# A change to a kernel

A Trainium2 kernel in raw Bass. Each change is traced through the code before it is run; then its result is given, and at the end why.

## The inputs

From the reference program:

~~~python
kernel_name = 'mk_gnn_resnorm_d2_gnn_r8_48f0ff'
~~~

The reference program's inputs, by name, type and shape:

~~~text
x: float32 [6250, 128]
src: int32 [206250]
dst: int32 [206250]
edge_attr_64: float32 [206250, 64]
L0_gnn_W_pre: float32 [320, 128]
L0_gnn_b_pre: float32 [128]
L0_gnn_W_post1: float32 [1664, 128]
L0_gnn_b_post1: float32 [128]
L0_gnn_W_post2: float32 [128, 128]
L0_gnn_b_post2: float32 [128]
L1_gnn_gcn_w: float32 [128, 128]
L1_gnn_gcn_b: float32 [128]
L1_gnn_gat_w: float32 [128, 256]
L1_gnn_att_src: float32 [2, 128]
L1_gnn_att_dst: float32 [2, 128]
L1_gnn_gat_b: float32 [128]
L1_gnn_ln_gamma: float32 [128]
L1_gnn_ln_beta: float32 [128]
~~~

## The kernel

This version passes the check below. Parts that the changes do not touch are left out, as marked.

~~~python
from contextlib import ExitStack
import concourse.bass as bass
from concourse import mybir
F32 = mybir.dt.float32
BF16 = mybir.dt.bfloat16
F16 = mybir.dt.float16
I32 = mybir.dt.int32
ALU = mybir.AluOpType
ACT = mybir.ActivationFunctionType
ds = bass.ds
N = 6250
E = 206250
NP = 6400
NB = NP // 128
# ... lines 15 to 19 left out
W = 32
# ... lines 21 to 28 left out
WD = 6
DW = 30
DB = WD * DW
# ... lines 32 to 39 left out
KW = 64 + W
# ... lines 41 to 44 left out
    def at(self, n=0):
        return self.i + (self.o + n)
    def slot(self, m):
        return self.o % m
    def uses(self, m, n=0):
        return (self.i + (self.o + m * (1 + n))) // m
    def first(self, m):
        return isinstance(self.i, int) and self.i + self.o < m
def pipeline(eng, T, U, D, stages):
    for i in range(D):
        for lag, f in stages:
            if i >= lag:
                f(Entry(i // U * U, i % U - lag))
    with eng.bass.Fori(D, T, U, engines=bass.OrderedEngineSet([eng.engine])) as i:
        for k in range(U):
            for lag, f in stages:
                f(Entry(i, k - lag))
    for k in range(D):
        for lag, f in stages:
            if k < lag:
                f(Entry(T, k - lag))
# ... lines 66 to 76 left out
def build(nc, d, out, upto=99):
    with ExitStack() as top:
        def sem(name):
            return top.enter_context(nc.semaphore(name))
        def sbt(stack, name, shape, dt=F32):
            return stack.enter_context(nc.sbuf_tensor(name, shape, dt))
# ... lines 83 to 98 left out
        TAB = dram("TAB", [NP, 130])
        ADT = dram("ADT", [NP, 2])
# ... lines 101 to 105 left out
        ident = sbt(top, "ident", [128, 128])
# ... lines 107 to 110 left out
        onesb = sbt(top, "onesb", [128, 128], BF16)
# ... lines 112 to 115 left out
        with ExitStack() as ph:
# ... lines 117 to 163 left out
            def _(e):
                e.dma_start(wsd[:, 0, :], d["wpre"][0:128, :]).then_inc(p_in, 16)
                e.dma_start(wsd[:, 1, :], d["wpre"][128:256, :]).then_inc(p_in, 16)
                for k in range(2):
                    c = slice(k * NP // 2, (k + 1) * NP // 2)
# ... lines 169 to 180 left out
            def _(e):
                e.memset(ident[:, :], 0.0).then_inc(p_c, 1)
                e.wait_ge(p_c, 1)
                e.affine_select(out=ident[:, :], in_=ident[:, :], compare_op=ALU.not_equal, fill=1.0,
                                base=0, pattern=[[-1, 128]], channel_multiplier=1).then_inc(p_c, 1)
                e.memset(ones[:, :], 1.0).then_inc(p_c, 1)
                e.memset(onesb[:, :], 1.0).then_inc(p_c, 1)
                e.iota(iotaW[:, :], pattern=[[1, WB0]], base=0, channel_multiplier=0,
                       allow_small_or_imprecise_dtypes=True).then_inc(p_c, 1)
                e.iota(cols[:, 5:6], pattern=[[0, 1]], base=0, channel_multiplier=1,
                       allow_small_or_imprecise_dtypes=True).then_inc(p_c, 1)
                e.iota(iotaC[:, :], pattern=[[1, NPR]], base=0, channel_multiplier=0,
                       allow_small_or_imprecise_dtypes=True).then_inc(p_c, 1)
                e.iota(tcol[:, :], pattern=[[128, TJ]], base=0, channel_multiplier=1,
                       allow_small_or_imprecise_dtypes=True).then_inc(p_c, 1)
                e.iota(odd[:, :], pattern=[[0, 1]], base=0, channel_multiplier=1).then_inc(p_c, 1)
# ... lines 197 to 230 left out
            def _(e):
# ... lines 232 to 242 left out
                for b in range(NB):
# ... lines 244 to 247 left out
                    e.copy(stg[:, g % 2, b % 5, :], pw[b % 4][:, 0:256]).then_inc(p_ev, 1)
# ... lines 249 to 263 left out
            def _(e):
# ... lines 265 to 275 left out
                Q = lambda k: rows[0:1, k, 0:NPR]
# ... lines 277 to 345 left out
                    if g >= 1:
                        e.wait_ge(p_vo, 16 * g)
                    ch.sync()
                    src = mc[0:n, q, :, 0:4].rearrange("c p s -> c s p")
                    dst = mc[0:n, q, :, 4:8].rearrange("c p s -> c s p")
                    part = lambda a: a.rearrange("c (s p) -> c s p", s=4)
                    ch(e.tensor_scalar(part(hl[0:n, 0, :]), src, 7, None, ALU.arith_shift_right))
                    ch(e.tensor_scalar(part(hl[0:n, 1, :]), src, 127, None, ALU.bitwise_and))
                    ch.sync()
                    ch(e.scalar_tensor_tensor(part(vo[0:n, :, 0]), dst, float(NB), part(hl[0:n, 0, :]), ALU.mult, ALU.add))
                    ch(e.tensor_copy(vo[0:n, :, 1], hl[0:n, 1, :]))
                    ch.sync()
                    eq = hl[0:n, 0, :].rearrange("c (p s) -> c p s", s=4)
                    ch(e.tensor_tensor(eq, mc[0:n, q, :, 4:8], mc[0:n, q, :, 8:12], ALU.is_equal))
                    ch.sync()
                    ch(e.scalar_tensor_tensor(mc[0:n, q, :, 8:12], eq, -65536.0, mc[0:n, q, :, 4:8],
                                              ALU.mult, ALU.add))
                    ch.raises(p_v)
                for b in range(0, NB, 10):
                    e.wait_ge(p_mm, b + 10)
                    ch(e.memset(acc[:, 0, b * 128:(b + 10) * 128], 0.0))
                ch.sync()
                e.wait_ge(p_z, 1)
        if upto < 1:
            return
        phase_l0(nc, d, locals())
        if upto < 2:
            return
        phase_n1(nc, d, locals())
        if upto < 3:
            return
        with ExitStack() as mid:
            gw = sbt(mid, "gw", [128, 128])
            gwT = sbt(mid, "gwT", [128, 2, 128])
            at = sbt(mid, "at", [128, 2, 2])
            gb = sbt(mid, "gb", [128, 3, 128])
            phase_sum(nc, d, locals())
            phase_gcn(nc, d, locals())
        if upto < 5:
            return
        phase_gat(nc, d, locals())
        phase_n3(nc, d, locals(), out)
def wait(e, s, v):
    if not isinstance(v, int) or v > 0:
        e.wait_ge(s, v)
def keep(e, regs, j, b):
    e.reg_mov(regs[j.slot(len(regs))], b)
    return b
def kept(e, regs, j):
    return e.snap(regs[j.slot(len(regs))], min_val=0, max_val=N)
def wait_sync(e, s, v, pad):
    e.wait_ge(s, v)
    e.sem_inc(pad, 1)
def load_T(e, tb, k):
    return e.value_load(tb[0:1, TK + k:TK + k + 1], min_val=NCH - TLESS, max_val=TMAX - TLESS) + TLESS
def chunk_of(e, tb, j):
    return e.value_load(tb[0:1, ds(j.at(), 1)], min_val=0, max_val=NCH - 1)
def pair_of(e, tb, j):
    return e.value_load(tb[0:1, ds(j.at(), 1)], min_val=0, max_val=NCH - 2)
def wait_pair(e, s, j, n):
    if j.o % 2 == 0:
        e.wait_ge(s[j.slot(4) // 2], n * j.uses(4))
def base_of(e, tb, j):
    return e.value_load(tb[0:1, ds(j.at() + TMAX, 1)], min_val=0, max_val=N)
def phase_l0(nc, d, v):
    sbt, pst = v["sbt"], v["pst"]
    used = []
    def sem(name):
        used.append(nc.alloc_semaphore(name=name))
        return used[-1]
    acc, baseF, tb = v["acc"], v["baseF"], v["tb"]
    ident, iotaW, nid, onesb = v["ident"], v["iotaW"], v["nid"], v["onesb"]
    Atab, Btab, MM, MD, DF = v["Atab"], v["Btab"], v["MM"], v["MD"], v["DF"]
    with ExitStack() as ph:
        ms = sbt(ph, "ms", [128, 4, 4], I32)
        md = sbt(ph, "md", [128, 4, 8], I32)
        ZR = sbt(ph, "ZR", [128, 4, CH])
        WB = sbt(ph, "WB", [128, 4, 128])
        dstb = tb[:, :].bitcast(F32).rearrange("p (a n) -> p a n", a=4)
        mm2 = sbt(ph, "mm2", [128, 2, 2, 2 * CH], BF16)
# ... lines 426 to 435 stand in the diff
        BK = [pst(ph, f"BK{k}", [128, CH]) for k in range(2)]
        TT = pst(ph, "TT", [128, 512])
        S1v = TT[:, 0:6 * W].rearrange("p (a n) -> p a n", a=3)[:, :, 0:W]
        S2v = TT[:, 3 * W:7 * W].rearrange("p (a n) -> p a n", a=2)[:, :, 0:W]
        l_we = sem("l_we")
        l_ms = [sem(f"l_ms{k}") for k in range(2)]
        l_md = [sem(f"l_md{k}") for k in range(2)]
        l_in = [sem(f"l_in{k}") for k in range(2)]
        l_db = [sem(f"l_db{k}") for k in range(2)]
        l_m = [sem(f"l_m{k}") for k in range(2)]
        l_g = [v["sem"](f"l_g{k}") for k in range(4)]
        s_zr = sem("l_zr")
        s_oh = sem("l_oh")
        s_p1 = sem("l_p1")
        s_d2 = sem("l_d2")
        s_r = sem("l_r")
        s_a1 = sem("l_a1")
        s_p2 = sem("l_p2")
        s_p2t = sem("l_p2t")
        s_e1 = sem("l_e1")
        s_t1 = sem("l_t1")
        s_d3 = sem("l_d3")
        s_p3 = [sem(f"l_p3{a}") for a in range(2)]
        s_a2 = [sem(f"l_a2{a}") for a in range(2)]
        s_sq = sem("l_sq")
        s_p4 = sem("l_p4")
        s_e2 = sem("l_e2")
        s_d4a = sem("l_d4a")
        s_d4b = sem("l_d4b")
        s_i = sem("l_i")
        s_pool = v["s_pool"]
        s_pad = v["s_pad"]
        s_sync = v["s_sync"]
        blk = ph.enter_context(nc.Block())
        U, D = 4, 8
        @blk.sync
        def _(e):
            for k in range(4):
                e.dma_start(WB[0:64, k, :], d["wpre"][256:320, :]).then_inc(l_we, 16)
            T = load_T(e, tb, 0)
            regs = [e.alloc_register(f"l_chunk{k}") for k in range(4)]
            def loads(j):
                if j.o % 2:
                    return
                o = Entry(j.i, j.o + 1)
                c = keep(e, regs, j, pair_of(e, tb, j))
                bases = base_of(e, tb, j), base_of(e, tb, o)
                k, e0, done = j.slot(4), c * CH, j.at(-2)
                r = k // 2
                two = slice(k, k + 2)
                if not j.first(4):
                    wait_sync(e, l_g[k], 64 * j.uses(4, -1), s_sync)
                    wait_sync(e, l_g[k + 1], 64 * j.uses(4, -1), s_sync)
                e.dma_start(ms[:, two, :], d["meta"][ds(c, 2), :, 0:4].rearrange("a p s -> p a s")).then_inc(l_ms[r], 16)
                if not j.first(4):
                    wait_sync(e, s_p1, done, s_sync)
                e.dma_start(ZR[0:64, two, :].rearrange("p a n -> p (a n)"), d["eft"][:, ds(e0, 2 * CH)]).then_inc(l_in[r], 16)
                for h in range(2):
                    e.dma_start(WB[64:KW, k + h, :], Btab[ds(bases[h], W), :]).then_inc(l_in[r], 16)
                if not j.first(4):
                    wait_sync(e, s_zr, done, s_sync)
                e.dma_start(dstb[64:KW, two, :].rearrange("p a n -> p (a n)"),
                            DF[ds(e0, 2 * CH)].partition_broadcast(W)).then_inc(l_db[r], 16)
            def load_dst(j):
                if j.o % 2:
                    return
                k = j.slot(4)
                c = e.snap(regs[k], min_val=0, max_val=NCH - 2)
                if not j.first(4):
                    wait_sync(e, s_oh, j.at(-2), s_sync)
                e.dma_start(md[:, k:k + 2, :], MD[ds(c, 2), :, 4:12].rearrange("a p s -> p a s")).then_inc(l_md[k // 2], 16)
            pipeline(e, T, U, D, [(0, loads), (2, load_dst)])
        @blk.gpsimd
        def _(e):
            T = load_T(e, tb, 0)
            def gather(j):
                k = j.slot(4)
                wait_pair(e, l_ms, j, 16)
                if not j.first(4):
                    wait(e, s_d2, j.at(-3))
                e.sem_inc(s_pool, 1)
                for s in range(4):
                    e.indirect_dma_start(G[:, k, s, :], None, Atab,
                                         bass.IndirectOffsetOnAxis(ap=ms[:, k, s:s + 1], axis=0)).then_inc(l_g[k], 16)
            pipeline(e, T, U, D, [(0, gather)])
# ... lines 521 to 527 stand in the diff
                k = j.slot(4)
                wait_pair(e, l_db, j, 16)
                e.tensor_scalar(ZR[64:KW, k, :], dstb[64:KW, k, :], baseF[64:KW, ds(j.at(), 1)], nid[64:KW, 0:1],
                                ALU.subtract, ALU.is_equal).then_inc(s_zr, 1)
            def d2(j):
                wait(e, s_p1, j.at(1))
                wait(e, l_g[j.slot(4)], 64 * j.uses(4))
                e.tensor_tensor(EE[:, j.slot(4), 1, :], Z[j.slot(2)][:, :],
                                G[:, j.slot(4), :, :].rearrange("p s f -> p (s f)"), ALU.add).then_inc(s_d2, 1)
# ... lines 537 to 542 stand in the diff
                                       ALU.add, ALU.is_equal).then_inc(s_oh, 1)
            def d3(j):
                k, q = j.slot(4), j.slot(2)
                wait(e, s_p2t, j.at(1))
                wait_pair(e, l_m, j, 16)
                if not j.first(1):
                    wait(e, s_d3, j.at())
                e.tensor_tensor_scan(ST[:, q, 0, :], mm2[:, k // 2, 0, ds(k % 2 * CH, CH)], ET[q][:, :], ST[:, 1 - q, 0, CH - 1:CH],
                                     ALU.mult, ALU.max)
                e.tensor_tensor_scan(ST[:, q, 1, :], mm2[:, k // 2, 1, ds(k % 2 * CH, CH)], ET[q][:, :], ST[:, 1 - q, 1, CH - 1:CH],
                                     ALU.max, ALU.min).then_inc(s_d3, 1)
            regs = [e.alloc_register(f"l_base{k}") for k in range(4)]
            def base(j):
                keep(e, regs, j, base_of(e, tb, j))
            def d4(j, S, n, lo, turn, s_out):
                b = kept(e, regs, j)
                wait(e, s_t1, turn)
                if not j.first(1):
                    wait(e, s_out, j.at())
                a = acc[:, lo:lo + n, ds(b, W)]
                e.tensor_tensor(a, a, S, ALU.add).then_inc(s_out, 1)
            def d4a(j):
# ... lines 565 to 571 stand in the diff
            def a1(j):
                q = j.slot(4)
                wait(e, s_d2, j.at(1))
                e.activation(EE[:, q, 0, :], EE[:, q, 1, :], ACT.Relu).then_inc(s_r, 1)
# ... lines 576 to 584 stand in the diff
                c = pair_of(e, tb, j)
                r = j.slot(4) // 2
                if not j.first(4):
                    wait(e, s_d3, j.at(-2))
                    e.sem_inc(s_pad, 1)
                e.dma_start(mm2[:, r, :, :], MM[:, ds(c * CH, 2 * CH)].partition_broadcast(128)).then_inc(l_m[r], 16)
            def back(j, a):
                q = j.slot(2)
                wait(e, s_p3[a], j.at(1))
                e.copy(BS[:, q, a, :], BK[a][:, :]).then_inc(s_a2[a], 1)
            def a2a(j):
                back(j, 0)
            def a2b(j):
                back(j, 1)
            def e1(j):
# ... lines 600 to 613 stand in the diff
            e.wait_ge(s_i, 2)
            T = load_T(e, tb, 0)
            def p1(j):
                q, k = j.slot(2), j.slot(4)
                wait(e, s_zr, j.at(1))
                wait_pair(e, l_in, j, 48)
                if not j.first(2):
                    wait(e, s_d2, j.at(-1))
                for s in range(4):
                    mm = e.matmul(Z[q][:, s * 128:(s + 1) * 128], ZR[0:KW, k, s * 128:(s + 1) * 128], WB[0:KW, k, :],
                                  start=True, stop=True)
                mm.then_inc(s_p1, 1)
            def p2(j):
                q, k = j.slot(2), j.slot(4)
                wait(e, s_sq, j.at(1))
                for s in range(4):
                    mm = e.transpose(ET[q][:, s * 128:(s + 1) * 128], EE[:, k, 0, s * 128:(s + 1) * 128], ident[:, :])
# ... lines 631 to 642 stand in the diff
                wait(e, s_e2, j.at(-1))
# ... lines 644 to 663 stand in the diff
                    wait(e, s_d3, j.at(1))
                for s in range(4):
                    mm = e.transpose(BK[a][:, s * 128:(s + 1) * 128], ST[:, q, a, s * 128:(s + 1) * 128], ident[:, :])
                mm.then_inc(s_p3[a], 1)
            def p3a(j):
                p3(j, 0)
            def p3b(j):
                p3(j, 1)
            def p4(j):
# ... lines 673 to 682 stand in the diff
        if before is not None and i < n:
            before(i)
        for lag, f in stages:
            if 0 <= i - lag < n:
                f(i - lag)
def recycle(nc, used):
    with nc.Block() as blk:
        @blk.gpsimd
        def _(e):
            for s in used:
                e.sem_clear(s)
    for s in used:
        nc.release_semaphore(s)
def phase_n1(nc, d, v):
    sbt, pst = v["sbt"], v["pst"]
    used = []
    def sem(name):
        used.append(nc.alloc_semaphore(name=name))
        return used[-1]
    acc, ident, ones, dinv = v["acc"], v["ident"], v["ones"], v["dinv"]
    iotaW, nid, RPD = v["iotaW"], v["nid"], v["RPD"]
    X1D, XS, DQ, DEG = v["X1D"], v["XS"], v["DQ"], v["DEG"]
    NG = len(GROUPS)
    with ExitStack() as ph:
        w1 = sbt(ph, "w1", [128, 13, 128])
        w2 = sbt(ph, "w2", [128, 128])
        b1 = sbt(ph, "b1", [128, 1])
        b2 = sbt(ph, "b2", [128, 1])
        xt = sbt(ph, "xt", [128, 3, 512])
        mean = sbt(ph, "mean", [128, 2, 512])
        std = sbt(ph, "std", [128, 2, 512])
        dq = sbt(ph, "dq", [128, 3, 3, 512])
        nm = sbt(ph, "nm", [NB, 4, 128])
        nt = sbt(ph, "nt", [NB, 4, 128])
        tmp = sbt(ph, "tmp1", [128, 4, 512])
        hh = sbt(ph, "hh", [128, 2, 512])
        xb = sbt(ph, "xb", [128, 2, 512])
        rr = sbt(ph, "rr", [128, 2, 512])
        x1 = sbt(ph, "x1", [128, 2, 4, 128])
        tri = sbt(ph, "tri", [NB, NB])
        inc = sbt(ph, "inc", [NB, 128])
        rp = sbt(ph, "rp", [NB, 128])
        c2 = sbt(ph, "c2", [NB, 2])
        bn = sbt(ph, "bn1", [128, 4, 6])
        mv = sbt(ph, "mv1", [128, 2, 4, 2])
        vd = sbt(ph, "vd1", [128, 2, 4])
        PP = [pst(ph, f"PP{k}", [128, 512]) for k in range(3)]
        PY = pst(ph, "PY", [128, 512])
        TR = [pst(ph, f"TR{k}", [128, 512]) for k in range(2)]
        XT = pst(ph, "XT", [128, 512])
        DG = pst(ph, "DG", [128, 512])
        P1 = [PP[1], DG]
        n_w = sem("n_w")
        n_x = [sem(f"n_x{k}") for k in range(3)]
        n_dq = sem("n_dq")
        n_q = [sem(f"n_q{k}") for k in range(3)]
        s_dg = sem("n_dg")
        s_d1 = sem("n_d1")
        s_lg = sem("n_lg")
        s_nm = sem("n_nm")
        s_tq = sem("n_tq")
        s_dv = sem("n_dv")
        n_o = [sem(f"n_o{k}") for k in range(2)]
        s_var = sem("n_var")
        s_sq = sem("n_sq")
        s_a2 = sem("n_a2")
        s_b = sem("n_b")
        s_d = sem("n_d")
        s_h = sem("n_h")
        s_y = sem("n_y")
        s_e = sem("n_e")
        s_r = sem("n_r")
        s_f1 = sem("n_f1")
        s_rs = sem("n_rs")
        s_f2 = sem("n_f2")
        s_s = sem("n_s")
        s_k = sem("n_k")
        s_v = sem("n_v")
        s_su = sem("n_su")
        s_ba = sem("n_ba")
# ... lines 763 to 765 left out
        def cols(g):
            o, n = GROUPS[g]
            return slice(o, o + n), n, n // 128
# ... lines 769 to 908 left out
        def _(e):
# ... lines 910 to 933 left out
            def k(g):
                c, n, _ = cols(g)
                e.wait_ge(s_s, g + 1)
                e.copy(acc[:, 1, c], XT[:, 0:n]).then_inc(s_k, 1)
            steps(NG, [(2, h), (4, rs), (6, k), (0, roots)])
        @blk.tensor
        def _(e):
            e.wait_ge(s_dv, 1)
            e.transpose(DG[:, 0:NB], nm[:, 3, :], ident[0:NB, 0:NB]).then_inc(s_tq, 1)
# ... lines 943 to 951 left out
            def r(g):
# ... lines 953 to 957 left out
                for b in range(nb):
                    mm = e.transpose(TR[q][:, b * 128:(b + 1) * 128], rr[:, q, b * 128:(b + 1) * 128], ident[:, :])
                mm.then_inc(s_r, 1)
            def s(g):
# ... lines 962 to 965 left out
                for b in range(nb):
                    o = c.start + b * 128
                    mm = e.transpose(XT[:, b * 128:(b + 1) * 128], acc[:, 0, o:o + 128], ident[:, :])
                mm.then_inc(s_s, 1)
            def b(g):
# ... lines 971 to 979 left out
                for p, t in ((1, P1[q]), (2, PP[2]), (0, PP[0])):
# ... lines 981 to 984 left out
                    for k in range(4):
                        mm = e.matmul(t[:, 0:n], w1[:, 1 + 4 * p + k, :], agg[k],
                                      start=(p > 0 and k == 0), stop=(k == 3))
                mm.then_inc(s_b, 1)
            steps(NG, [(3, y), (4, r), (6, s), (1, b)])
    recycle(nc, used)
def phase_sum(nc, d, v):
    sbt, pst = v["sbt"], v["pst"]
# ... lines 993 to 996 left out
    acc, ident, iotaW = v["acc"], v["ident"], v["iotaW"]
    XS, RPD, VL, WTD, tb, baseF = v["XS"], v["RPD"], v["VL"], v["WTD"], v["tb"], v["baseF"]
    s_sync, s_pool = v["s_sync"], v["s_pool"]
    with ExitStack() as ph:
# ... lines 1001 to 1016 left out
        oh = sbt(ph, "ohc", [128, 4, 4, W])
        CP = [pst(ph, f"CP{k}", [128, 512]) for k in range(2)]
        OT = [pst(ph, f"OT{k}", [128, 512]) for k in range(2)]
        S = [pst(ph, f"Sc{k}", [128, 512]) for k in range(2)]
        TV = [pst(ph, f"TV{k}", [128, 512]) for k in range(2)]
        rest = acc[:, 2:5, :].rearrange("p a n -> p (a n)")
        C = [rest[:, k * NB * DB:(k + 1) * NB * DB].rearrange("p (h n) -> p h n", h=NB) for k in range(2)]
        before = rest[:, NB * DB:NB * DB + 4 * NR * RUN]
# ... lines 1025 to 1096 left out
        def _(e):
            e.iota(iotaD[:, :], pattern=[[1, WD * NB]], base=0, channel_multiplier=0,
                   allow_small_or_imprecise_dtypes=True).then_inc(s_io, 1)
            e.iota(iotaR[:, :], pattern=[[1, RUN]], base=0, channel_multiplier=0,
                   allow_small_or_imprecise_dtypes=True).then_inc(s_io, 1)
            e.iota(wb[:, :], pattern=[[128, NR]], base=0, channel_multiplier=1,
# ... lines 1103 to 1126 left out
        def _(e):
# ... lines 1128 to 1184 left out
            def onehot(x):
# ... lines 1186 to 1189 left out
                e.scalar_tensor_tensor(oh[:, k, :, :], iotaW[:, 0:W].unsqueeze(1).to_broadcast([128, 4, W]),
# ... lines 1191 to 1231 left out
        def _(e):
            e.sem_inc(s_ev, 2)
            for g in range(NR):
                e.wait_ge(s_vt, g + 1)
                for c in range(2):
                    e.copy(VA[:, c, :, g * 128:(g + 1) * 128],
                           TV[g % 2][:, c * 256:(c + 1) * 256].rearrange("p (t w) -> p t w", t=2)).then_inc(s_va, 1)
            def block(w0, k0, b, es):
                if b:
                    wait(e, s_ap, w0 // DW + 1)
                for j in range(DW):
                    w, q = w0 + j, (k0 + j) % 2
                    wait(e, s_pm, w + 1)
                    e.copy(C[b % 2][:, :, j * WD:(j + 1) * WD],
# ... lines 1246 to 1248 left out
        def _(e):
# ... lines 1250 to 1252 left out
            def apply(k, lo, hi):
                for h in range(lo, hi):
                    mm = e.matmul(OT[k][:, 0:DB], acc[:, 0, h * 128:(h + 1) * 128], C[k][:, h, :],
                                  start=(h == 0), stop=(h == NB - 1))
                if hi == NB:
                    mm.then_inc(s_ap, 1)
            def gathered(x):
# ... lines 1260 to 1264 left out
                for s in range(4):
                    m = e.matmul(S[q][:, 0:W], G[:, k, s, :], oh[:, k, s, :], start=(s == 0), stop=(s == 3))
# ... lines 1267 to 1270 left out
            def block(w0, k0, b, es):
                for j in range(DW):
# ... lines 1273 to 1275 left out
                    for t in range(2):
                        mm = e.matmul(CP[q][:, 0:WD * NB], O1[:, k, t, :], O2[:, k, t, :], start=(t == 0), stop=(t == 1))
                    mm.then_inc(s_pm, 1)
# ... lines 1279 to 1287 left out
            for g in range(NR):
# ... lines 1289 to 1292 left out
                for t in range(2):
                    e.transpose(TV[g % 2][:, t * 128:(t + 1) * 128], vm[:, g, t * 128:(t + 1) * 128], ident[:, :])
                    mm = e.transpose(TV[g % 2][:, 256 + t * 128:256 + (t + 1) * 128],
                                     R[:, g, t * RUN + 1:(t + 1) * RUN:2], ident[:, :])
                mm.then_inc(s_vt, 1)
# ... lines 1298 to 1305 left out
def phase_gcn(nc, d, v):
    sem, sbt, pst = v["sem"], v["sbt"], v["pst"]
    acc, ident, ones, dinv = v["acc"], v["ident"], v["ones"], v["dinv"]
    TAB, ADT = v["TAB"], v["ADT"]
    NG = len(GROUPS)
    with ExitStack() as ph:
        gw, gwT, at, gb, w = v["gw"], v["gwT"], v["at"], v["gb"], v["l_gw"]
# ... lines 1313 to 1321 left out
        Q = [pst(ph, f"Q{k}", [128, 512]) for k in range(2)]
        HT = pst(ph, "HT", [128, 512])
        AB = pst(ph, "AB", [128, 512])
        LR = [pst(ph, f"LR{k}", [128, 512]) for k in range(2)]
        PV = AB[:, 500:504]
# ... lines 1327 to 1342 left out
        def cols(g):
            o, n = GROUPS[g]
            return slice(o, o + n), n, n // 128
# ... lines 1346 to 1350 left out
        def _(e):
            e.wait_ge(w, 112)
            def score_vectors():
                for h in range(2):
                    for k in range(2):
                        mm = e.matmul(PV[:, 2 * k + h:2 * k + h + 1], gwT[:, h, :], at[:, k, h:h + 1], start=True, stop=True)
                mm.then_inc(s_pv, 1)
            def q(g):
# ... lines 1359 to 1361 left out
                for b in range(nb):
                    mm = e.matmul(Q[g % 2][:, b * 128:(b + 1) * 128], acc[:, 1, c.start + b * 128:c.start + (b + 1) * 128],
                                  gw[:, :], start=True, stop=True)
                mm.then_inc(s_q, 1)
            def t(g):
# ... lines 1367 to 1370 left out
                for b in range(nb):
                    mm = e.transpose(HT[:, b * 128:(b + 1) * 128], ts[:, g % 4, b, 0:128], ident[:, :])
                mm.then_inc(s_t, 1)
            def a(g):
# ... lines 1375 to 1382 left out
                for h in range(2):
                    mm = e.matmul(LR[h][0:1, 0:n], vv[:, 2, h:h + 1], acc[:, 1, c], start=True, stop=True)
                mm.then_inc(s_ab, 1)
# ... lines 1386 to 1441 left out
            def first(g):
                f1(g)
                if g == 0:
                    e.wait_ge(s_pv, 1)
                    ch(e.tensor_copy(vv[:, 0:2, :].rearrange("p k h -> p (k h)"), PV[:, :]))
                    ch.sync()
                    ch(e.tensor_tensor(vv[:, 2, :], vv[:, 0, :], vv[:, 1, :], ALU.add))
                    ch.raises(s_vv)
            steps(NG, [(1, f2), (0, first), (3, gg)])
        @blk.scalar
        def _(e):
# ... lines 1453 to 1463 left out
            def c1(g):
                c, n, nb = cols(g)
                e.wait_ge(s_t, g + 1)
                for h in range(2):
                    i = e.copy(acc[:, 1 + h, c], HT[:, 0:n])
# ... lines 1469 to 1486 left out
def phase_gat(nc, d, v):
    sem, sbt, pst = v["sem"], v["sbt"], v["pst"]
    acc, baseF, tb, iotaW = v["acc"], v["baseF"], v["tb"], v["iotaW"]
    ident, ones, TAB, ADT = v["ident"], v["ones"], v["TAB"], v["ADT"]
    with ExitStack() as ph:
# ... lines 1492 to 1521 left out
        s_t1 = sem("g_t1")
# ... lines 1523 to 1525 left out
        s_a1 = sem("g_a1")
# ... lines 1527 to 1541 left out
        s_i = sem("g_i")
# ... lines 1543 to 1545 left out
        U, D = 8, 8
        @blk.sync
        def _(e):
            T = load_T(e, tb, 1)
            def load(j):
# ... lines 1551 to 1553 left out
                if not j.first(8):
                    wait_sync(e, l_g[k], before[0], s_sync)
                    for s in (s_nq, s_a1, s_lt0):
# ... lines 1557 to 1559 left out
            pipeline(e, T, U, D, [(0, load)])
        @blk.gpsimd
        def _(e):
            T = load_T(e, tb, 1)
# ... lines 1564 to 1572 left out
            pipeline(e, T, U, D, [(0, gather)])
        @blk.vector
        def _(e):
            e.memset(zw[:, :], 0.0).then_inc(s_i, 1)
            e.memset(zm[:, :], 0.0).then_inc(s_i, 1)
            e.memset(neg[:, :], -1.0).then_inc(s_i, 1)
            e.tensor_tensor(i2[:, :], ident[:, 0:2 * W], ident[:, 2 * W:4 * W], ALU.add).then_inc(s_i, 1)
            T = load_T(e, tb, 1)
            base = {}
            regs = [e.alloc_register(f"g_base{k}") for k in range(8)]
            L = lambda b: acc[0:1, 3:5, ds(b, W)]
            UD = lambda b: ((slice(0, 128), acc[:, 1:3, ds(b, W)], 0), (slice(32, 33), acc[32:33, 3:5, ds(b, W)], 4 * W))
# ... lines 1585 to 1599 left out
            def masked(j):
# ... lines 1601 to 1603 left out
                if not j.first(2):
                    wait(e, s_t1, j.at(-1))
# ... lines 1606 to 1610 left out
            def highest(j):
                q = j.slot(2)
                wait(e, s_t1, j.at(1))
# ... lines 1614 to 1625 left out
            def new_max(j):
                q = j.slot(2)
                base[0] = keep(e, regs, j, base_of(e, tb, j))
# ... lines 1629 to 1634 left out
                e.tensor_tensor(lr[:, q, :].rearrange("p (n h) -> p h n", h=2), L(base[0]),
# ... lines 1636 to 1639 left out
            def step_max(j):
# ... lines 1641 to 1644 left out
                e.tensor_tensor(df[:, q, :].rearrange("p (n h) -> p h n", h=2), L(base[0]),
                                ln[:, q, 0, :].rearrange("p (n h) -> p h n", h=2), ALU.subtract).then_inc(s_df, 1)
            def leak(j):
                q = j.slot(2)
                wait(e, s_a1, j.at(1))
                e.scalar_tensor_tensor(TE[:, q, :], TE[:, q, :], 0.2, TE[:, q, :], ALU.mult, ALU.max).then_inc(s_lk, 1)
            def rescale(j):
                base[1] = kept(e, regs, j)
# ... lines 1653 to 1655 left out
                for p, a, o in UD(base[1]):
                    i = e.tensor_tensor(a, a, sr(j, p, 2 * W), ALU.mult)
                i.then_inc(s_u1, 1)
            def add(j):
                wait(e, s_u1, j.at(1))
                for p, a, o in UD(base[1]):
                    i = e.tensor_tensor(a, a, sr(j, p, o), ALU.add)
                i.then_inc(s_u, 1)
            pipeline(e, T, U, D, [(7, rescale), (3, new_max), (1, window), (3, step_max), (7, add),
                                  (2, highest), (1, outside), (2, score), (1, masked), (2, leak_score), (3, leak)])
        @blk.scalar
        def _(e):
            T = load_T(e, tb, 1)
            def a1(j):
# ... lines 1670 to 1674 left out
                e.activation(TE[:, q, :], MT[q][:, 0:256], ACT.Identity, bias=ad[:, k, 0:1]).then_inc(s_a1, 1)
# ... lines 1676 to 1680 left out
            def keep_max(j):
                b = base_of(e, tb, j)
                wait(e, s_df, j.at(1))
                e.copy(acc[0:1, 3:5, ds(b, W)], ln[:, j.slot(2), 0, :].rearrange("p (n h) -> p h n", h=2)).then_inc(s_st, 1)
            def a3(j):
                q = j.slot(2)
                wait(e, s_t3, j.at(1))
                e.copy(nl[:, q, :], NL[:, 0:1]).then_inc(s_nl, 1)
# ... lines 1689 to 1696 left out
            def a4(j):
# ... lines 1698 to 1701 left out
                e.copy(P[:, q, :], PT[q][:, 0:256]).then_inc(s_p, 1)
            pipeline(e, T, U, D, [(5, a4), (4, a3), (3, a2), (3, keep_max), (2, a1)])
        @blk.tensor
        def _(e):
            e.wait_ge(s_i, 4)
            T = load_T(e, tb, 1)
# ... lines 1708 to 1710 left out
            def t1(j):
                q = j.slot(2)
                wait(e, s_m, j.at(1))
                if not j.first(2):
                    wait(e, s_a1, j.at(-1))
                warm(MT[q], 2)
                for s in range(2):
                    m = e.transpose(MT[q][:, s * 128:(s + 1) * 128],
                                    M[:, q, 2 * s:2 * s + 2, :, :].rearrange("p s n h -> p (s n h)"), ident[:, :])
                m.then_inc(s_t1, 1)
            def t2(j):
# ... lines 1722 to 1724 left out
                e.transpose(LT[0:1, 0:4 * W], lt[:, j.slot(2), 2:3], ident[:, :]).then_inc(s_t2, 1)
# ... lines 1726 to 1731 left out
            def t4(j):
# ... lines 1733 to 1737 left out
                for s in range(2):
                    m = e.transpose(PT[q][:, s * 128:(s + 1) * 128], EX[:, q, s * 128:(s + 1) * 128], ident[:, :])
# ... lines 1740 to 1754 left out
            pipeline(e, T, U, D, [(6, t5), (4, t4), (3, t3), (2, t2), (1, t1)])
def phase_n3(nc, d, v, out):
    sem, sbt, pst = v["sem"], v["sbt"], v["pst"]
    acc, ident, X1D = v["acc"], v["ident"], v["X1D"]
    NG, NB, R = len(GROUPS), NP // 128, 3
    with ExitStack() as ph:
# ... lines 1761 to 1795 left out
        def cols(g):
            o, n = GROUPS[g]
            return slice(o, o + n), n, n // 128
# ... lines 1799 to 1827 left out
        def _(e):
            e.wait_ge(s_den, 32)
            e.transpose(DN[:, 0:2 * NB], dt[:, :], ident[0:2 * NB, 0:2 * NB]).then_inc(s_td, 1)
            e.wait_ge(w, 64)
            def mm(g):
# ... lines 1833 to 1837 left out
                for b in range(nb):
                    cc = slice(c.start + b * 128, c.start + (b + 1) * 128)
# ... lines 1840 to 1843 left out
            steps(NG, [(0, mm)])
# ... lines 1845 to 1946 left out
def lay_out(x, src, dst, edge_attr_64, np):
# ... lines 1948 to 1953 left out
    a = {
        "xT": np.concatenate([np.asarray(x).T, np.zeros((128, NP - N), np.float32)], axis=1),
        "lin": lin,
        "meta": np.concatenate([chunks(x).transpose(0, 2, 1) for x in (src, dst, lin[2:])], axis=2),
        "eft": np.concatenate([np.asarray(edge_attr_64).T, np.zeros((64, pad), np.float32)], axis=1),
    }
    return a
def arrays_of(np, i):
# ... lines 1962 to 1972 left out
    a["gatwT"] = g("L1_gnn_gat_w").T
    a["atts"] = g("L1_gnn_att_src").T
    a["attd"] = g("L1_gnn_att_dst").T
# ... lines 1976 to 1993 left out
~~~

## The check

Each version is built for the chip and then run in the instruction-level simulator with its race detector on. The run must end, and the outputs must be finite and agree with the reference within bounds. A version can fail by a data race, a semaphore race, a deadlock, NaN or inf, wrong values, a read of memory that it has not written, or a refusal by the build. The simulator fills memory that was never written with NaN and refuses most reads of bytes that still belong to an earlier tile.

## Change 1, to the kernel above

~~~diff
--- before.py
+++ after.py
@@ -426,10 +426,10 @@
         G = sbt(ph, "G", [128, 4, 4, 128])
         EE = sbt(ph, "EE", [128, 4, 2, CH])
         oh = sbt(ph, "oh", [128, 4, 8, W])
-        ohb = sbt(ph, "ohb", [128, 2, 4, W], BF16)
+        ohb = sbt(ph, "ohb", [128, 4, 4, W], BF16)
         ST = sbt(ph, "ST", [128, 2, 2, CH])
         BS = sbt(ph, "BS", [128, 2, 2, CH])
-        SN = sbt(ph, "SN", [128, 2, 128])
+        SN = sbt(ph, "SN", [128, 2, 2, 128])
         Z = [pst(ph, f"Z{k}", [128, CH]) for k in range(2)]
         ET = [pst(ph, f"ET{k}", [128, CH]) for k in range(2)]
         SS = pst(ph, "SS", [128, 512])
@@ -521,7 +521,7 @@
         @blk.vector
         def _(e):
             e.memset(ST[:, :, :, :], 0.0).then_inc(s_i, 1)
-            e.memset(SN[:, :, :], 0.0).then_inc(s_i, 1)
+            e.memset(SN[:, :, :, :], 0.0).then_inc(s_i, 1)
             e.wait_ge(s_i, 2)
             T = load_T(e, tb, 0)
             def d1(j):
@@ -537,6 +537,8 @@
             def hot(j):
                 k = j.slot(4)
                 wait_pair(e, l_md, j, 16)
+                if not j.first(4):
+                    wait(e, s_p4, j.at(-3))
                 e.scalar_tensor_tensor(oh[:, k, :, :], iotaW[:, 0:W].unsqueeze(1).to_broadcast([128, 8, W]),
                                        baseF[:, ds(j.at(), 1)],
                                        md[:, k, :].unsqueeze(2).to_broadcast([128, 8, W]),
@@ -565,7 +567,7 @@
                 d4(j, S1v, 3, 0, j.at(1), s_d4a)
             def d4b(j):
                 d4(j, S2v, 2, 3, j.at(3), s_d4b)
-            pipeline(e, T, U, D, [(4, base), (2, d2), (0, d1), (3, hot), (4, d3), (4, d4a), (6, d4b)])
+            pipeline(e, T, U, D, [(4, base), (2, d2), (0, d1), (3, hot), (4, d3), (5, d4a), (7, d4b)])
         @blk.scalar
         def _(e):
             T = load_T(e, tb, 0)
@@ -576,9 +578,9 @@
                 wait(e, s_r, j.at(1))
                 e.activation(EE[:, q, 1, :], EE[:, q, 0, :], ACT.Square).then_inc(s_sq, 1)
             def half(j):
-                q = j.slot(2)
+                k = j.slot(4)
                 wait(e, s_oh, j.at(1))
-                e.copy(ohb[:, q, :, :], oh[:, j.slot(4), 0:4, :]).then_inc(s_a1, 1)
+                e.copy(ohb[:, k, :, :], oh[:, k, 0:4, :]).then_inc(s_a1, 1)
             def masks(j):
                 if j.o % 2:
                     return
@@ -600,14 +602,16 @@
                 wait(e, s_p2, j.at(1))
                 if j.first(1):
                     e.wait_ge(s_i, 2)
-                else:
-                    wait(e, s_t1, j.at())
-                e.copy(SN[0:W, :, :], SS[0:W, 0:256].rearrange("p (a n) -> p a n", a=2)).then_inc(s_e1, 1)
+                if not j.first(2):
+                    wait(e, s_t1, j.at(-1))
+                q = j.slot(2)
+                e.copy(SN[0:W, q, :, :], SS[0:W, q * 256:(q + 1) * 256].rearrange("p (a n) -> p a n", a=2)).then_inc(s_e1, 1)
             def e2(j):
                 wait(e, s_p4, j.at(1))
-                wait(e, s_t1, j.at(2))
-                e.copy(SN[W:2 * W, :, :], SS[W:2 * W, 0:256].rearrange("p (a n) -> p a n", a=2)).then_inc(s_e2, 1)
-            pipeline(e, T, U, D, [(4, e1), (2, a1), (2, masks), (6, e2), (5, a2a), (5, a2b), (3, half)])
+                wait(e, s_t1, j.at(1))
+                q = j.slot(2)
+                e.copy(SN[W:2 * W, q, :, :], SS[W:2 * W, q * 256:(q + 1) * 256].rearrange("p (a n) -> p a n", a=2)).then_inc(s_e2, 1)
+            pipeline(e, T, U, D, [(5, e1), (2, a1), (2, masks), (6, e2), (5, a2a), (5, a2b), (3, half)])
         @blk.tensor
         def _(e):
             e.wait_ge(l_we, 64)
@@ -631,12 +635,12 @@
                 mm.then_inc(s_p2t, 1)
                 wait(e, s_oh, j.at(1))
                 for s in range(4):
-                    mm = e.matmul(SS[0:W, 0:256], oh[:, k, s, :], EE[:, k, :, s * 128:(s + 1) * 128],
+                    mm = e.matmul(SS[0:W, q * 256:(q + 1) * 256], oh[:, k, s, :], EE[:, k, :, s * 128:(s + 1) * 128],
                                   start=(s == 0), stop=(s == 3))
                 mm.then_inc(s_p2, 1)
-            def halves():
+            def halves(j):
                 for a in range(2):
-                    t = e.transpose(TT[:, (1 + a) * 2 * W:(3 + a) * 2 * W], SN[:, a, :], ident[:, :])
+                    t = e.transpose(TT[:, (1 + a) * 2 * W:(3 + a) * 2 * W], SN[:, j.slot(2), a, :], ident[:, :])
                 return t
             def turn(j):
                 wait(e, s_e1, j.at(1))
@@ -644,20 +648,19 @@
                 if not j.first(1):
                     wait(e, s_d4a, j.at())
                 wait(e, s_d4b, j.at(-2))
-                return halves()
+                return halves(j)
             def t1(j):
-                q = j.slot(2)
                 turn(j)
                 wait(e, s_a1, j.at(1))
                 for s in range(4):
-                    mm = e.matmul(TT[:, 0:W], onesb[:, :], ohb[:, q, s, :], start=(s == 0), stop=(s == 3))
+                    mm = e.matmul(TT[:, 0:W], onesb[:, :], ohb[:, j.slot(4), s, :], start=(s == 0), stop=(s == 3))
                 mm.then_inc(s_t1, 1)
             def t2(j):
                 if j.o >= -2:
                     wait(e, s_e2, j.at(1))
                     wait(e, s_d4a, T)
                     wait(e, s_d4b, j.at())
-                    halves().then_inc(s_t1, 1)
+                    halves(j).then_inc(s_t1, 1)
             def p3(j, a):
                 q = j.slot(2)
                 if a == 0:
@@ -673,10 +676,10 @@
                 q, k = j.slot(2), j.slot(4)
                 wait(e, s_a2[1], j.at(1))
                 for s in range(4):
-                    mm = e.matmul(SS[W:2 * W, 0:256], oh[:, k, 4 + s, :], BS[:, q, :, s * 128:(s + 1) * 128],
+                    mm = e.matmul(SS[W:2 * W, q * 256:(q + 1) * 256], oh[:, k, 4 + s, :], BS[:, q, :, s * 128:(s + 1) * 128],
                                   start=(s == 0), stop=(s == 3))
                 mm.then_inc(s_p4, 1)
-            pipeline(e, T, U, D, [(6, p4), (5, p3a), (5, p3b), (1, p1), (4, t1), (6, t2), (3, p2)])
+            pipeline(e, T, U, D, [(6, p4), (5, p3a), (5, p3b), (1, p1), (5, t1), (7, t2), (3, p2)])
     recycle(nc, used)
 def steps(n, stages, before=None):
     for i in range(n + max(lag for lag, _ in stages)):
~~~

### Trace

1. The diff, in order.
- `ohb` goes from 2 to 4 slots (+512 bytes per partition). `SN` gains a two-slot axis (+1024 bytes). The `SN` memset becomes 4-D.
- `hot` gains a wait on `s_p4`.
- Vector lags: `d4a` 4 to 5, `d4b` 6 to 7.
- `half` writes `ohb` slot `j.slot(4)`.
- `e1` and `e2` use `SN` slot q and `SS` columns `q*256:(q+1)*256`. Their waits on `s_t1` change. `e1` lag goes 4 to 5.
- `p2` and `p4` write `SS` columns by q. `halves(j)` reads `SN` slot q. `t1` reads `ohb` by slot 4. `t1` lag goes 4 to 5, `t2` 6 to 7.

2. `SN` initialisation and shapes. The memset covers `[128, 2, 2, 128]`, so rows 64 to 127 of both slots hold zeros before `halves` transposes all 128 partitions. `e1` on its first entry waits `s_i` 2. `SS` is `[128, 512]` fp32, exactly one 2 KiB bank, so columns 0:256 and 256:512 fit. No operand changes engine or dtype.

3. Does the S2 half pair with the right chunk? `t1(j)` transposes slot j%2, holding S1 of j in rows 0:32 and S2 of j-2 in rows 32:64. Both have the same parity, so the slot agrees. `turn` waits `s_e2` at j-1, which is `e2(j-2)`. `d4b(j)` waits `s_t1` at j+3, which is `t1(j+2)`, the turn carrying S2 of j. The values are consistent.

4. `SN` reuse. `e1(j)` waits `s_t1` at j-1, so `t1(j-2)`, the last reader of that slot, is done; for j=2 that is count 1, `t1(0)`. `e2(j)` waits `s_t1` at j+1, so `t1(j)` has read the old rows 32:64. Both close on their printed waits.

5. `ohb` reuse. `half(j)` runs in scalar trip j+3 and overwrites what `t1(j-4)` reads. It has no wait of its own on `s_t1`. Earlier in the same trip come `e1(j-2)`, which waits `s_t1` at j-3, and `e2(j-3)`, which waits at j-2. For j=4, `e2(1)` waits for 2. Closed.

6. `oh` reuse. `hot(j)` waits `s_p4` at j-3, thus `p4(j-4)`. `p2(j-4)` is earlier on the TensorE, where matmuls complete in order. `p4(j-4)` itself waits `s_a2[1]` at j-3, raised by `a2b(j-4)` after `half(j-4)` on the FIFO ScalarE. Every old reader is covered.

7. Base registers. `base` keeps j at lag 4 and `d4b` reads at lag 7. At trip i, `base` writes slot (i-4)%4 = i%4, and `d4b` reads (i-7)%4 = (i+1)%4, overwritten only in trip i+1. Four registers suffice.

8. Cycles among the new waits? At trip i, `t1(i-5)` needs `e1(i-5)` from the start of scalar trip i, which needs `p2(i-5)` from PE trip i-2 and `t1(i-7)` from i-2. `e2(i-6)` needs `p4(i-6)`, first in PE trip i, and `t1(i-6)` from i-1. `hot(i-3)` needs `p4(i-7)` from i-1. `t1(i-5)` also needs `d4a(i-6)` and `d4b(i-8)`, both from vector trip i-1. No cycle.

9. Tail. `t2` has lag 7, so o runs -7 to -1 in the epilogue, and `j.o >= -2` selects T-2 and T-1. The Fori body has o from -7 to -4, so it never fires there. `s_t1` reaches T+2, and the last `d4b` (j = T-1) waits T+2. D = 8 exceeds every lag.

10. `BK` and `BS`. `p3a(j)` overwrites `BK[0]` in PE trip j+5, after `p4(j-1)`, which waits `s_a2[1]` at j; `a2a(j-1)` precedes `a2b(j-1)`. `a2a(j)` overwrites `BS` after `e2(j-1)` waited on `p4(j-1)`. Unaffected by the new lags.

11. `SS`, same columns. `p2(j)` reuses the half that `e1(j-2)` reads. In PE trip j+3, `t1(j-2)` precedes `p2(j)` and waits `s_e1` at j-1, meaning `e1(j-2)` is done. Same bytes are ordered. The new group's `start=True` clears bits over the whole bank in its quadrant, but not data, and each four-matmul group is issued without another between, so no sum is lost.

12. `SS`, the other columns. What orders `p2(j)` against `e1(j-1)`? Take j = 9.
- `p2(9)`, PE trip 12, writes `SS[0:32, 256:512]`. Its waits are `s_sq` 10 and `s_oh` 10. Ahead of it stand `t1(7)`, which waits `s_e1` 8, and `p4(6)`.
- `e1(8)`, scalar trip 13, reads `SS[0:32, 0:256]`. It waits `s_p2` 9, which is `p2(8)`, and `s_t1` 7, which is `t1(6)`.
- `s_sq` 10 comes from `a1(9)` in scalar trip 11, before `e1(8)`, so it proves nothing about `e1(8)`.
- Other scalar work ahead of `e1(8)` in trip 12 includes `e2(6)` (waits `s_p4` 7 and `s_t1` 7) and `a2b(7)` (waits `s_p3`); all of these PE instructions precede `p2(9)`. `half(9)`, also there, waits only on `s_oh`.

So neither waits on the other. The ScalarE read and the TensorE write touch one bank and one quadrant, partitions 0 to 31, at disjoint columns. The Trainium skill's PSUM page says that such a pair collides whatever the columns, raises `PSUM_COLLISION` and can return wrong data.

13. Did the earlier code close that pair? With `t1` at lag 4, PE trip j+3 ran `t1(j-1)`, which waits `s_e1` at j, before `p2(j)`. The lag move to 5 removed that order. The older overlap of `p4` with `e1` lies in different quadrants (rows 32:64 against 0:32), which the same page allows.

14. `p4(j)` against `e2(j-1)`, rows 32:64: `p4(j)` waits `s_a2[1]` at j+1, raised by `a2b(j)` in scalar trip j+5, after `e2(j-1)` in the same trip. Ordered. Only the `p2`/`e1` pair is open.

15. Weighing. Values, counts, slot reuse and the tail all hold, and no deadlock appears. The one fault is the unordered pair `p2(j)` and `e1(j-1)` in bank `SS`, quadrant 0, recurring each trip from j = 1. The forecast is a data race reported as a PSUM bank conflict; the remaining doubt is whether the detector judges by bank and quadrant or only by bytes.

Verdict before the run: it fails with a data race (chance of passing: 27 in 100).

### Result

The version failed with a data race.

~~~text
PsumBankConflict: PSUM bank conflict (core 0): Activation READ(SS) and the earlier PE WRITE(SS) both use PSUM bank 4, partitions 0-31, and nothing orders them: the earlier instruction is PE instruction #184 and engine Activation is only synchronized with PE instructions through #172.
Prior Instruction I-2584 :  PE Matmult out=[dt.float32@SS_set+256:[[512, 32], [1, 256]]] in=[dt.float32@EE_set+1408:[[4096, 128], [512, 2], [1, 128]], dt.float32@oh_set+352:[[1024, 128], [1, 32]]] start_tensor_calc=False stop_tensor_calc=True tile_size=(128, 32) tile_position=(0, 0)  update:S[l_p2]++1
Current Instruction I-2240 : ACT TensorCopy wait:S[l_i]>=2 out=[dt.float32@SN_set:[[512, 32], [1, 256]]] in=[dt.float32@SS_set:[[512, 32], [1, 256]]]  update:S[l_e1]++1
~~~

## Trying a fix

Step 12 found this fault. The ACT instruction I-2240, which waits `l_i`, is `e1(0)` reading `SS` columns 0:256; the PE instruction I-2584 writes `SS`+256 and reads `oh`+352 (slot 1, s = 3), so it is `p2(1)`. `p2(j)` has to wait for `e1(j-1)` before its `SS` matmuls.

~~~diff
--- before.py
+++ after.py
@@ -635,4 +635,5 @@
                 mm.then_inc(s_p2t, 1)
                 wait(e, s_oh, j.at(1))
+                wait(e, s_e1, j.at())
                 for s in range(4):
                     mm = e.matmul(SS[0:W, q * 256:(q + 1) * 256], oh[:, k, s, :], EE[:, k, :, s * 128:(s + 1) * 128],
~~~

Count j on `s_e1` means `e1(j-1)` has read `SS`, so `p2(j)` no longer meets it. The risk is a deadlock: `p2(j)`, PE trip j+3, now waits for the first stage of scalar trip j+4. Scalar trip j+3 needs `p4(j-3)` and both `p3` calls of j-2, all ahead of `p2(j)`, and `hot(j)`, which needs only `p4(j-4)`. `e1(j-1)` needs `p2(j-1)` and `t1(j-3)`, also earlier. No cycle appears; a hidden second conflict is the remaining doubt. Chance of passing: 88 in 100.

The patched version passed the check.

The run confirms that the wait on `s_e1` closes the pair without a deadlock; it shows nothing of a chip, where the patched version was not run. It is a cure that gives up the overlap of `p2(j)` with `e1(j-1)`, though the later lags stay. The same wait ahead of the `ET` transposes would likely do too, but holds them as well. The forecast's "`hot(j)`, which needs only `p4(j-4)`" is false: `hot` also waits on `l_md`.

## Why change 1 failed

Bank and quadrant decide, not bytes: this is the rule of the Trainium skill's PSUM page and of the message. Before the change, `turn` in `t1(j-1)` gave the order by its wait on `s_e1`. That page measured this engine pair raising `PSUM_COLLISION` on trn2 even at disjoint columns, so a chip would be harmed when the accesses overlap; this kernel on a chip is not run.

The trace in hindsight. The forecast was right. Step 12 decided it, and its trace at j = 9 uses the same pair that the message reports at j = 1, as step 15's "from j = 1" says. Step 13 names the lost protection correctly. The result settles step 15's doubt: the check judges by bank and partitions, for the reported columns are disjoint. The patched version passed with that one order restored, which bears out step 14's "Only the `p2`/`e1` pair is open" as far as the check can tell.

To carry over. When a PSUM buffer is double-buffered by columns inside one bank, or a pipeline lag around such a buffer moves, check which wait orders the TensorE write of one slot against another engine's access to the other slot in the same 32-partition quadrant.
